# A change to a kernel

A Trainium2 kernel in raw Bass. Each change is traced through the code before it is run; then its result is given, and at the end why.

## The inputs

From the reference program:

~~~python
kernel_name = 'mk_recurrent_d1_jaxref_r4_8a5df0'
~~~

The reference program's inputs, by name, type and shape:

~~~text
L0_attn_hidden_states: float32 [8, 512, 512]
L0_attn_Wqkv_w: float32 [4096, 512]
L0_attn_Wqkv_b: float32 [4096]
L0_attn_lambda_q1: float32 [128]
L0_attn_lambda_k1: float32 [128]
L0_attn_lambda_q2: float32 [128]
L0_attn_lambda_k2: float32 [128]
L0_attn_subln_w: float32 [256]
L0_attn_out_w: float32 [512, 2048]
L0_attn_out_b: float32 [512]
L0_ffn_weight: float32 [512, 512]
L0_ffn_bias: float32 [512]
~~~

## The kernel

This version passes the check below. Parts that the changes do not touch are left out, as marked.

~~~python
import math
from collections import namedtuple
from contextlib import ExitStack
import concourse.bass as bass
from concourse import mybir
F32 = mybir.dt.float32
F16 = mybir.dt.float16
BF16 = mybir.dt.bfloat16
I32 = mybir.dt.int32
ALU = mybir.AluOpType
ACT = mybir.ActivationFunctionType
AX = mybir.AxisListType
MAX_REDUCE = bass.bass_isa.ReduceOp.max
P = 128
B, S, HID = 8, 512, 512
NT = S // P
NC = HID // P
G = 4
CH = 4096
D = 128
E = 2 * D
QC, KC, VC = 0, 16, 24
OC = 16
STEPS = 8
NS = G * STEPS
# ... lines 26 to 28 left out
HID_ROOT = math.sqrt(HID) * 1.001
EXP_MASK = 0x7F800000
X_SCALE = 16.0
# ... lines 32 to 35 left out
AHEAD = 3
PH = 4 - AHEAD
# ... lines 38 to 40 left out
QUANT_AT = {(s + ds, slot): [(k + a, op) for a, op in ops] for s, k in ((1, 0), (3, 2)) for ds, slot, ops in (
    (0, "maxima", [(0, 0), (0, 1), (0, 2), (0, 3)]),
    (0, "projected", [(0, 4), (0, 5), (1, 0), (1, 1), (1, 2), (1, 3)]),
    (1, "projected", [(1, 4), (1, 5)]))}
# ... lines 45 to 47 left out
W_STEP = STEPS
PROJ_AT = (0, 0, 1, 2, 3, 4, 6, 7)
PROJ = [("k", 0), ("k", 1), ("q", 0), ("q", 1), ("q", 2), ("q", 3), ("v", 0), ("v", 1)]
LAST_PIECES = [[(0, 1), (1, 2), (2, 3), (3, 4), (4, 6), (6, 9), (9, 12), (12, 16)], [(0, 16)]]
LAST_STEP = 3 * STEPS - 2
def schedule(has_prev, has_next):
    steps = [[] for _ in range(NS)]
    for g in (1, 2, 3):
        at = PROJ_AT if g < 3 else (0, 0, 1, 1, 2, 3, 3, 4)
        for s, (kind, j) in zip(at, PROJ):
            steps[(g - 1) * STEPS + s].append((kind, g, j))
    for k in range(NT):
# ... lines 60 to 74 stand in the diff
        pieces = [(k, p) for k in range(NT - 2) for p in range(len(LAST_PIECES[k]))]
# ... lines 76 to 82 stand in the diff
    rows = []
    for b in range(-1, B):
        steps = schedule(b > 0, b < B - 1) if b >= 0 else [PROLOGUE]
        for step in steps:
            row = []
            for kind, g, j in step:
                gate = 4 * b + j
# ... lines 90 to 101 stand in the diff
def place(n):
# ... lines 103 to 109 stand in the diff
                return f.n
    raise KeyError((kind, b, g, j))
WB = 2 * NC * G
# ... lines 113 to 120 stand in the diff
            order.append(("fill", i))
            i += 1
    return order + [("fill", m) for m in range(i, len(PROLOGUE))] + [("scores", 0)] + [("o", n) for n in range(OB)] \
        + [("ahead", 0)]
def build(nc, x_d, wqkv_d, bqkv_d, lq1_d, lk1_d, lq2_d, lk2_d, sub_d, ow_d, ob_d, fw_d, fb_d, out_d):
# ... lines 126 to 128 left out
    with ctx:
        def sb(name, shape, dt):
            return ctx.enter_context(nc.sbuf_tensor(name, shape, dt))
        def sem(name):
            return ctx.enter_context(nc.semaphore(name))
        wqkv = sb("wqkv", [P, 2, NC, CH], F16)
        wout = sb("wout", [P, 2, OC, HID], F16)
        wffn = sb("wffn", [P, NC, HID], BF16)
        xT = sb("xT", [P, 2, NC, S], F16)
        heads = sb("heads", [P, 8192], F32)
        qkv = sb("qkv", [P, 8192], F32)
        oT = heads[:].bitcast(F16).rearrange("p (c s t) -> p c s t", s=2, c=OC)
        qkv16 = qkv[:].bitcast(F16).rearrange("p (u n) -> p u n", u=2)
# ... lines 142 to 144 left out
        xin = sb("xin", [P, NT, HID], F32)
        aq = sb("aq", [P, NT, HID], BF16)
        aqT = sb("aqT", [P, NC, P], BF16)
        gate = sb("gate", [P, NT, HID], F32)
        pp = sb("pp", [P, S], F32)
        ph = sb("ph", [P, PH, 2 * S], F16)
        pT = sb("pT", [P, AHEAD, 2 * NT, P], F16)
        on = sb("on", [P, 2, 2, 2, P], F16)
        junk = sb("junk", [P, E], BF16)
        v32 = sb("v32", [P, 2, E], F32)
# ... lines 155 to 161 stand in the diff
        fbias = sb("fbias", [P, HID], F32)
# ... lines 163 to 168 stand in the diff
        amax = sb("amax", [P, G, 8], F32)
        scl = sb("scl", [P, G, 8], F32)
        bsc = sb("bsc", [P, G, 8], F32)
        ssc = sb("ssc", [P, 16], F32)
        small = sb("small", [P, 64], F32)
# ... lines 174 to 197 left out
        ps = ctx.enter_context(nc.psum_tensor("ps", [P, 8, 512], F32))
        fbank = [ps[:, 0, :], ps[:, 1, :]]
# ... lines 200 to 209 left out
        res_free = sem("res_free")
        consts = sem("consts")
# ... lines 212 to 230 left out
        pT_done = [sem(f"pT_done{u}") for u in range(AHEAD)]
# ... lines 232 to 239 left out
        fill_done = sem("fill_done")
        fill_hi = sem("fill_hi")
        fill_free = sem("fill_free")
# ... lines 243 to 247 left out
        gated = sem("gated")
        summed = sem("summed")
        stat1 = sem("stat1")
        stat2 = sem("stat2")
        veps = sem("veps")
# ... lines 253 to 258 stand in the diff
        round_done = sem("round_done")
        q_done = sem("q_done")
        block = ctx.enter_context(nc.Block())
        def wait(eng, s, value):
            if isinstance(value, int) and value <= 0:
                return
            eng.wait_ge(s, value)
        def slot(kind, n):
# ... lines 267 to 281 left out
        def _(sp):
            sp.dma_start(bnat[0:32, :], bqkv_d.rearrange("(c p) -> c p", p=P)).then_inc(ld_small, 16)
            sp.dma_start(bnat[32:34, :], sub_d.rearrange("(c p) -> c p", p=P)).then_inc(ld_small, 16)
            def load_w(n):
                c = tile_chunk(n)
                sp.dma_start(slot("w", n), wqkv_d[c * P:(c + 2) * P, :].rearrange("(a p) h -> p a h", p=P))\
                  .then_inc(ld_w[n], 16)
            sp.dma_start(xin[:], x_v[0]).then_inc(ld_x, 16)
            for n, v in enumerate((lq1_d, lk1_d, lq2_d, lk2_d)):
                sp.dma_start(lam4[:, n * D:(n + 1) * D], v.partition_broadcast(P)).then_inc(ld_lam, 16)
            for n in range(4):
                load_w(n)
            sp.dma_start(vbias[:].rearrange("p g e -> p (g e)"),
# ... lines 295 to 300 stand in the diff
            for n in range(8):
                sp.wait_ge(su_sq, n // 4 + 2)
                sp.wait_ge(su_pe, 2 * (n + 5))
                nb, half = n // 2, n % 2
                sp.dma_start(slot("o", n), ow_d[nb * P:(nb + 1) * P, half * 1024:(half + 1) * 1024]
                             .rearrange("p (a n) -> p a n", a=2)).then_inc(ld_ow[n], 16)
            def transpose_p(n):
                w = place(n)[3]
                wait(sp, ph_lo, n + 1)
                wait(sp, pv_done, n - AHEAD + 1)
                sp.dma_start_transpose(pT[:, n % AHEAD, 0:2 * w // P, :], ph[:, n % PH, 0:2 * w])\
                  .then_inc(pT_done[n % AHEAD], 16)
            def transpose_o(n):
                b, g, r, _ = place(n)
                i, h = r // 2, r % 2
                wait(sp, on_lo, n + 1)
                if b and g == 0:
                    sp.wait_ge(fill_done, fill_of("out", b, 0, i) + 1)
                c = 4 * g + 2 * h
                sp.dma_start_transpose(oT[:, c:c + 2, :, i * P:(i + 1) * P].rearrange("p c s t -> p (c s) t"),
                                       on[:, h].rearrange("p c s t -> p (c s t)")).then_inc(oT_done[h], 16)
            def residual(b, k):
                sp.dma_start(xres[:], x_v[b, :, k, :]).then_inc(ld_res, 16)
            def store(b, k):
                sp.wait_ge(summed, b * NT + k + 1)
                sp.dma_start(out_v[b, :, k, :], res[:]).then_inc(res_free, 16)
            for n in range(AHEAD - 1):
                transpose_p(n)
            for n in range(NSTEPS):
                b, s = n // NS, n % NS
                if n + AHEAD - 1 < NSTEPS:
                    transpose_p(n + AHEAD - 1)
                if n == NSTEPS - 1:
                    store(b, 0)
                    residual(b, 1)
                if n:
                    transpose_o(n - 1)
# ... lines 338 to 346 stand in the diff
                    if s < 9:
                        residual(b - 1, (s - 1) // 2)
                if b == B - 1 and s == LAST_STEP:
                    residual(b, 0)
            transpose_o(NSTEPS - 1)
            for k in range(1, NT):
                if k > 1:
                    residual(B - 1, k)
                store(B - 1, k)
            sp.wait_ge(res_free, 16 + 16 * B * NT)
        @block.tensor
        def _(pe):
            mm, tr = nc.tensor.matmul, nc.tensor.transpose
            def split3(out, pairs, start=True, stop=True):
                n = len(pairs)
                for j, ((ah, al), (bh, bl)) in enumerate(pairs):
                    mm(out, ah, bh, start=start and j == 0, stop=False)
                    mm(out, ah, bl, start=False, stop=False)
                    last = mm(out, al, bh, start=False, stop=stop and j == n - 1)
                return last
            def fill(f):
                kind, g, j = f.kind, f.g, f.j
                wait(pe, fill_free, f.n - 1)
                bank = fbank[f.n % 2]
                if kind in ("q", "k"):
                    c = chunk_of(kind, g, j)
                    ch = slice(c * P, (c + 1) * P)
                    last = split3(bank, [((wqkv[:, 0, a, ch], wqkv[:, 1, a, ch]), (xT[:, 0, a, :], xT[:, 1, a, :]))
                                         for a in range(NC)])
                elif kind == "v":
                    c = chunk_of(kind, g, 0)
                    ch = slice(c * P, (c + 2) * P)
                    for half in range(2):
                        tok = slice((2 * j + half) * P, (2 * j + half + 1) * P)
# ... lines 381 to 393 stand in the diff
                else:
                    tok = slice(j * P, (j + 1) * P)
                    pairs = [((oT[:, c, 0, tok], oT[:, c, 1, tok]), (wout[:, 0, c, :], wout[:, 1, c, :]))
                             for c in range(OC)]
                    first, end = LAST_PIECES[j][g] if kind == "last" else (0, OC)
                    heads_in = f.out // NT * (G * NT) + j + 1
                    if first < OC - 4:
                        for h in range(2):
                            pe.wait_ge(oT_done[h], 16 * (heads_in + (G - 2) * NT))
                        last = split3(bank, pairs[first:min(end, OC - 4)], start=first == 0, stop=False)
                    if end == OC:
                        for h in range(2):
                            pe.wait_ge(oT_done[h], 16 * (heads_in + (G - 1) * NT))
                        last = split3(bank, pairs[OC - 4:], start=False)
                last.then_inc(fill_done, 1)
            def scores(n):
                b, g, r, w = place(n)
                i, h = r // 2, r % 2
                if r < 2 and n >= 2:
                    pe.wait_ge(fill_free, fill_of("q", b, g, 2 * h + 1) + 1)
                wait(pe, ph_lo, n - 1)
                for m in range(2):
                    q, k = qT[g % 2], kT[g % 2]
                    tok = slice(i * P, w)
                    out = sc_ps[n % 2][:, m, 0:w]
                    qh, ql = q[:, 0, 2 * h + m, tok], q[:, 1, 2 * h + m, tok]
                    mm(out, qh, k[:, 0, m, 0:w], start=True, stop=False)
                    mm(out, qh, k[:, 1, m, 0:w], start=False, stop=False)
                    last = mm(out, ql, k[:, 0, m, 0:w], start=False, stop=True)
                last.then_inc(scores_done, 1)
            def attend(n):
                b, g, r, w = place(n)
                i, u, t = r // 2, n % 2, n % AHEAD
                if r in (0, 4):
                    pe.wait_ge(v_lo, 8 * b + 2 * g + (1 if r == 0 else 2))
                pe.wait_ge(pT_done[t], 16 * (n // AHEAD + 1))
                wait(pe, on_lo, n - 1)
# ... lines 431 to 446 stand in the diff
                if kind == "scores":
                    pe.wait_ge(fill_free, len(PROLOGUE) - 4)
                    scores(0)
                    continue
                if kind == "ahead":
                    pe.wait_ge(su_free, WB + OB)
                    pe.wait_ge(fill_free, len(PROLOGUE) - 2)
                    for a in range(1, AHEAD):
# ... lines 455 to 458 left out
                wait(pe, su_free, m - (SETUP_BANKS - 1))
                for c in range(4):
                    last = tr(setup_bank(m)[:, c * P:(c + 1) * P], slot(kind, n // 2)[:, n % 2, c * P:(c + 1) * P], ident[:])
                last.then_inc(su_pe, 1)
            for n in range(NSTEPS):
                b, s = n // NS, n % NS
# ... lines 465 to 480 stand in the diff
                fill(f)
        @block.scalar
        def _(act):
            run = nc.scalar.activation
            act.wait_ge(su_req, 1)
            run(lamv[:, 2:4], lamv[:, 0:2], ACT.Exp).then_inc(su_exp, 1)
            def square(n):
                t, a = n // 2, n % 2
                act.wait_ge(ld_w[t], 16)
                c, col = tile_chunk(t) + a, 2 * (t % 4) + a
                ins = run(wqkv[:, 0, :, c * P:(c + 1) * P], slot("w", t)[:, a, :].rearrange("p (a n) -> p a n", a=NC),
                          ACT.Square, accum_out=amax[:, t // 4, col:col + 1])
                if n % 8 == 7:
                    ins.then_inc(su_sq, 1)
            def w_high(n):
# ... lines 496 to 499 left out
                run(wqkv[:, 0, :, c * P:(c + 1) * P], setup_bank(n).rearrange("p (a n) -> p a n", a=NC),
                    ACT.Copy, scale=scl[:, t // 4, col:col + 1]).then_inc(su_hi, 1)
            def o_square(t):
                act.wait_ge(ld_ow[t], 16)
                nb, c0 = t // 2, t % 2 * 8
                ins = run(wout[:, 0, c0:c0 + 8, nb * P:(nb + 1) * P],
                          slot("o", t).rearrange("p a (c n) -> p (a c) n", n=P), ACT.Square,
# ... lines 507 to 509 left out
            def o_high(n):
                act.wait_ge(su_scale, G + 1)
                act.wait_ge(su_pe, WB + n + 1)
                nb, c0 = n // 4, n % 4 * 4
                v = setup_bank(WB + n).rearrange("p (c e n) -> p e c n", c=2, e=2)
                w = wout[:, 0, c0:c0 + 4, nb * P:(nb + 1) * P].rearrange("p (c e) n -> p e c n", e=2)
                for e in range(2):
                    last = run(w[:, e], v[:, e], ACT.Copy, scale=subs[:, e:e + 1])
                last.then_inc(su_hi, 1)
            def fill(f):
                kind, g, j, n = f.kind, f.g, f.j, f.n
                bank = fbank[n % 2]
                if kind in ("q", "k"):
# ... lines 523 to 532 stand in the diff
                elif kind == "ffn":
                    act.wait_ge(fill_free, n + 1)
                    wait(act, gate_done, f.gate)
                    wait(act, v_lo, f.v)
                    run(t2, gate[:, j, :], ACT.Tanh, scale=0.5).then_inc(tanh_done, 1)
            def exps(n):
                u, w = n % 2, place(n)[3]
                wait(act, eps_done, n - 5)
                for a, m in enumerate((1, 0)):
                    act.wait_ge(max_done, 2 * n + a + 1)
                    sc = sc_ps[u][:, m, 0:w]
                    if m == 0:
                        wait(act, comb_done, n)
                    run(sc if m else pp[:, 0:w], sc, ACT.Exp, bias=ebias[:, u, m:m + 1], scale=-1.0,
                        accum_out=psum_l[:, n % 6, m:m + 1]).then_inc(exp_done, 1)
            def p_hi(n):
                u, w = n % 2, place(n)[3]
                act.wait_ge(comb_done, n + 1)
                if n >= PH:
                    act.wait_ge(pT_done[(n - PH) % AHEAD], 16 * ((n - PH) // AHEAD + 1))
                run(ph[:, n % PH, 0:w], sc_ps[u][:, 1, 0:w], ACT.Copy, scale=sigma).then_inc(ph_hi, 1)
            def square_o(n):
                act.wait_ge(pv_done, n + 1)
                run(junk[:], o_ps[n % 2], ACT.Square, scale=SQ_SCALE, accum_out=sumsq[:, n % 2:n % 2 + 1])\
                    .then_inc(sq_done, 1)
            def normalised(n):
                h = n % 2
                act.wait_ge(norm_done, n + 1)
# ... lines 561 to 567 stand in the diff
                    fill(FIRST[n])
                elif kind == "w":
                    if n >= WB - 8:
                        o_square(n - (WB - 8))
                    elif n % 8 < 4:
                        for a in range(2):
                            square(n // 8 * 8 + 8 + 2 * (n % 8) + a)
                    w_high(n)
                elif kind == "scores":
                    exps(0)
                elif kind == "ahead":
                    for a in range(1, AHEAD):
                        p_hi(a - 1)
                        exps(a)
                else:
                    o_high(n)
            def layer_norm(k, n):
                act.wait_ge(centred, n + 1)
                run(xin[:, k, :], xin[:, k, :], ACT.Identity, scale=rstd[:, n % NT, 1:2], bias=rstd[:, n % NT, 2:3])\
# ... lines 587 to 596 stand in the diff
                    exps(n + AHEAD)
                for f in PLAN[n]:
# ... lines 599 to 604 stand in the diff
        def _(dve):
            ts, tt, stt = nc.vector.tensor_scalar, nc.vector.tensor_tensor, nc.vector.scalar_tensor_tensor
            links = [0]
            def link(ins):
# ... lines 609 to 611 left out
            def power_scale(out, value, power, done=None):
                link(ts(value, value, 2.0 ** -30, None, ALU.max))
                link(ts(value.bitcast(I32), value.bitcast(I32), EXP_MASK, None, ALU.bitwise_and))
                last = ts(out.bitcast(I32), value.bitcast(I32), -1.0, float((254 + power) << 23), ALU.mult, ALU.add)
                if done is not None:
                    last.then_inc(done, 1)
                    last = nc.vector.memset(apart, 0.0)
                link(last)
            def quantise(op, src, q1, q2, out, n):
# ... lines 621 to 625 left out
                if op == 0:
                    wait(dve, round_done, n)
                    ts(q1.bitcast(I32), src.bitcast(I32), EXP_MASK, None, ALU.bitwise_and).then_inc(q_link, 1)
                elif op == 1:
                    nc.vector.tensor_reduce(out=am[:, 0, :], in_=blk(src), axis=AX.X, op=ALU.max,
                                            apply_absolute_value=True).then_inc(q_link, 1)
                elif op == 2:
                    wait(dve, q_link, base + 2)
                    ts(bits[:, 1, :], bits[:, 0, :], EXP_MASK, None, ALU.bitwise_and).then_inc(q_link, 1)
                    wait(dve, q_link, base + 3)
                    ts(bits[:, 2, :], bits[:, 1, :], float(ROUND - (2 << 23)), None, ALU.add).then_inc(q_link, 1)
                elif op == 3:
                    wait(dve, q_link, base + 4)
                    stt(out=blk(q1.bitcast(I32)), in0=blk(q1.bitcast(I32)), scalar=float(ROUND),
                        in1=wide(bits[:, 2, :]), op0=ALU.add, op1=ALU.max).then_inc(step_done, 1)
                elif op == 4:
                    wait(dve, round_done, n + 1)
                    stt(out=blk(q2), in0=wide(am[:, 1, :]), scalar=1.5, in1=blk(q2), op0=ALU.mult,
                        op1=ALU.min).then_inc(q_link, 1)
                else:
                    wait(dve, q_link, base + 5)
                    stt(out=blk(out), in0=wide(am[:, 1, :]), scalar=-1.5, in1=blk(q2), op0=ALU.mult,
                        op1=ALU.max).then_inc(q_done, 1)
            dve.wait_ge(su_bT, 1)
            link(nc.vector.tensor_copy(bT, ps[:, 7, 0:34]))
            for c0, c1, col in ((KC, 8, 0), (QC, 16, 2), (VC, 8, 6)):
                last = nc.vector.tensor_copy(bgrp[:, :, col:col + c1 // G],
                                             bT[:, c0:c0 + c1].rearrange("p (g c) -> p g c", g=G))
            link(last)
            link(stt(out=babs, in0=bgrp, scalar=-1.0, in1=bgrp, op0=ALU.mult, op1=ALU.max))
            def scales(g):
# ... lines 657 to 661 left out
                ts(bsc[:, g, :], bgrp[:, g, :], X_SCALE, None, ALU.mult)
                s4 = ssc[:, 4 * g:4 * g + 4]
                for m in range(4):
                    tt(s4[:, m:m + 1], scl[:, g, 2 + m:3 + m], scl[:, g, m % 2:m % 2 + 1], ALU.mult)
                ts(vbias[:, g, :], vbias[:, g, :], scl[:, g, 6:7], X_SCALE, ALU.mult, ALU.mult)
# ... lines 667 to 672 left out
            def w_low(n):
# ... lines 674 to 676 left out
                stt(out=wqkv[:, 1, :, c * P:(c + 1) * P], in0=setup_bank(n).rearrange("p (a n) -> p a n", a=NC),
                    scalar=scl[:, t // 4, col:col + 1], in1=wqkv[:, 0, :, c * P:(c + 1) * P],
                    op0=ALU.mult, op1=ALU.subtract).then_inc(su_free, 1)
            def o_bound():
                dve.wait_ge(su_sq, G + 1)
# ... lines 682 to 684 left out
            def o_scales():
                dve.wait_ge(su_red, G + 1)
                link(tt(otmp[:, 4:5], otmp[:, 2:3], otmp[:, 3:4], ALU.mult))
                power_scale(otmp[:, 5:6], otmp[:, 4:5], 14)
                ts(subs, bT[:, 32:34], otmp[:, 5:6], 1.0 - LAMBDA_INIT, ALU.mult, ALU.mult).then_inc(su_scale, 1)
                link(nc.vector.reciprocal(otmp[:, 6:7], otmp[:, 5:6]))
                ts(obias[:], obias[:], 0.5, None, ALU.mult)
                link(ts(cout, otmp[:, 6:7], 0.5 / ON_SCALE, None, ALU.mult))
            def o_low(n):
# ... lines 694 to 698 left out
                for e in range(2):
                    last = stt(out=w[1][:, e], in0=v[:, e], scalar=subs[:, e:e + 1], in1=w[0][:, e],
                               op0=ALU.mult, op1=ALU.subtract)
                last.then_inc(su_free, 1)
            dve.wait_ge(ld_lam, 64)
            for m in range(2):
                last = tt(lam2[:, m * D:(m + 1) * D], lam4[:, 2 * m * D:(2 * m + 1) * D],
                          lam4[:, (2 * m + 1) * D:(2 * m + 2) * D], ALU.mult)
            link(last)
            nc.vector.tensor_reduce(out=lamv[:, 0:2], in_=lam2[:, 0:2 * D].rearrange("p (m d) -> p m d", m=2),
                                    axis=AX.X, op=ALU.add).then_inc(su_req, 1)
            def lambdas():
                dve.wait_ge(su_exp, 1)
                link(tt(lamv[:, 4:5], lamv[:, 2:3], lamv[:, 3:4], ALU.subtract))
                link(ts(lamv[:, 5:6], lamv[:, 4:5], LAMBDA_INIT, None, ALU.add))
                link(ts(neglam, lamv[:, 5:6], -1.0, None, ALU.mult))
                link(tt(lamv[:, 6:7], lamv[:, 5:6], neglam, ALU.max))
                link(ts(lamv[:, 7:8], lamv[:, 6:7], float(S), 1.0, ALU.mult, ALU.add))
                power_scale(sigma, lamv[:, 7:8], 14)
            def layer_norm(k, n, loaded):
                wait(dve, xn_done, n - NT + 1)
                if k == 0:
                    wait(dve, ld_x, loaded)
                nc.vector.bn_stats(stats[:, n % NT, :], xin[:, k, :]).then_inc(stat1, 1)
                wait(dve, stat1, n + 1)
                nc.vector.memset(apart, 0.0)
                nc.vector.bn_aggr(mv[:, n % NT, :], stats[:, n % NT, :]).then_inc(stat2, 1)
            def quantise_x(b, k, op):
                if (k, op) == (0, 0):
                    wait(dve, v_lo, STEPS * b + 2)
                    wait(dve, gate_done, b * NT)
                quantise(op, xin[:, k, :], t2 if b else res[:], xin[:, k, :], aq[:, k, :], b * NT + k + (NT if b else 0))
            def quantise_w(k, op):
                if (k, op) == (0, 0):
                    dve.wait_ge(ld_fw, 16)
                quantise(op, gate[:, k, :], res[:], xres[:], gate[:, k, :].bitcast(BF16)[:, 0:HID], NT + k)
            def fill(f):
                kind, g, j, n = f.kind, f.g, f.j, f.n
                bank = fbank[n % 2]
                if kind in ("q", "k"):
                    dve.wait_ge(fill_hi, f.hi + 1)
# ... lines 740 to 765 stand in the diff
                    tt(gate[:, j, :], bank, fbias[:], ALU.add).then_inc(fill_free, 1)
                elif kind == "last" and LAST_PIECES[j][g][1] < OC:
                    dve.wait_ge(fill_done, n + 1)
                    nc.vector.memset(apart, 0.0).then_inc(fill_free, 1)
                else:
                    dve.wait_ge(fill_done, n + 1)
                    dve.wait_ge(res_free, 16 * (f.out + 1))
                    stt(out=res[:], in0=bank, scalar=cout, in1=obias[:], op0=ALU.mult, op1=ALU.add)\
                        .then_inc(fill_free, 1)
            def maxima(n, m):
                b, g, r, w = place(n)
                u = n % 2
                dve.wait_ge(scores_done, n + 1)
                c = 4 * g + 2 * (r % 2) + m
                sc = sc_ps[u][:, m, 0:w]
                nc.vector.tensor_tensor_reduce(sc, sc, mask[:, S - w:S], ssc[:, c:c + 1], BIG, ALU.add, ALU.min,
                                               ebias[:, u, m:m + 1]).then_inc(max_done, 1)
            def combine(n):
                u, w = n % 2, place(n)[3]
                dve.wait_ge(coef_done, n + 1)
                stt(out=sc_ps[u][:, 1, 0:w], in0=sc_ps[u][:, 1, 0:w], scalar=coef[:, u:u + 1], in1=pp[:, 0:w],
                    op0=ALU.mult, op1=ALU.add).then_inc(comb_done, 1)
            def p_lo(n):
                u, w = n % 2, place(n)[3]
                dve.wait_ge(ph_hi, n + 1)
                stt(out=ph[:, n % PH, w:2 * w], in0=sc_ps[u][:, 1, 0:w], scalar=sigma, in1=ph[:, n % PH, 0:w],
                    op0=ALU.mult, op1=ALU.subtract).then_inc(ph_lo, 1)
            def normalised_lo(n):
                h = n % 2
                dve.wait_ge(on_hi, n + 1)
                stt(out=on[:, h, :, 1, :], in0=o_ps[h].rearrange("p (c t) -> p c t", c=2),
                    scalar=norm[:, n % 6, 1:2], in1=on[:, h, :, 0, :], op0=ALU.mult, op1=ALU.subtract)\
                    .then_inc(on_lo, 1)
            for k in range(NT):
                layer_norm(k, k, 16)
                if k == 0:
                    lambdas()
# ... lines 803 to 808 stand in the diff
                if kind == "fill":
                    fill(FIRST[n])
                    if n == len(PROLOGUE) - 2:
                        o_bound()
                elif kind == "scores":
                    maxima(0, 1)
                    maxima(0, 0)
                elif kind == "ahead":
                    for a in range(1, AHEAD):
                        combine(a - 1)
                        maxima(a, 1)
                        p_lo(a - 1)
                        maxima(a, 0)
                elif kind == "w":
                    if n % 8 == 0:
                        scales(n // 8)
                    w_low(n)
                else:
                    if n == 0:
                        o_scales()
                    o_low(n)
            def prepare(b, s, slot):
                for k, op in QUANT_AT.get((s, slot), ()):
                    quantise_x(b, k, op)
                if b == 0 and W_STEP <= s < W_STEP + NT and slot != "projected":
                    for op in range(4) if slot == "maxima" else range(4, QUANT):
                        quantise_w(s - W_STEP, op)
                for k in NORM_AT.get(s, ()) if slot == "projected" and b + 1 < B else ():
# ... lines 837 to 849 stand in the diff
                    normalised_lo(n - 1)
                for f in PLAN[n]:
# ... lines 852 to 871 stand in the diff
                                    base=0, pattern=[[-1, P]], channel_multiplier=1).then_inc(consts, 1)
# ... lines 873 to 879 stand in the diff
                wait(pool, q_added, n + 1)
                pt(q2, q2, q1, ALU.subtract).then_inc(round_done, 1)
            def root(n):
                m, r = mv[:, n % NT, :], rstd[:, n % NT, :]
                wait(pool, stat2, n + 1)
                pt(r[:, 0:1], m[:, 1:2], eps, ALU.add).then_inc(veps, 1)
                wait(pool, veps, n + 1)
                pt(r[:, 1:2], r[:, 0:1], minushalf, ALU.pow).then_inc(rstd_done, 1)
                wait(pool, rstd_done, n + 1)
                nc.gpsimd.tensor_scalar(r[:, 2:3], m[:, 0:1], r[:, 1:2], minusone, ALU.mult, ALU.mult).then_inc(centred, 1)
# ... lines 890 to 894 left out
            def bounds(g):
# ... lines 896 to 899 left out
                link(pt(b, b, root_hid.broadcast_to([P, 8]), ALU.mult))
# ... lines 901 to 905 left out
            for g in range(1, G):
                bounds(g)
            def round_x(b, k):
                round_off(xin[:, k, :], t2 if b else res[:], xin[:, k, :], b * NT + k + (NT if b else 0))
            def v_low(g, j, nv):
                pool.wait_ge(v_hi, nv + 1)
                pt(vv[g % 2][:, 1, 2 * j:2 * j + 2, :], v32[:], vv[g % 2][:, 0, 2 * j:2 * j + 2, :],
                   ALU.subtract).then_inc(v_lo, 1)
# ... lines 914 to 918 left out
            def gating(f):
                pool.wait_ge(tanh_done, f.gate + 1)
                pt(t2, t2, one.broadcast_to([P, HID]), ALU.add).then_inc(tanh_one, 1)
                pool.wait_ge(tanh_one, f.gate + 1)
                pt(gate[:, f.j, :], t2, gate[:, f.j, :], ALU.mult).then_inc(gate_done, 1)
            def finish(f):
                pool.wait_ge(fill_free, f.n + 1)
                pt(res[:], res[:], gate[:, f.j, :], ALU.mult).then_inc(gated, 1)
                pool.wait_ge(gated, f.out + 1)
                pool.wait_ge(ld_res, (f.out + 1) * 16)
                pt(res[:], res[:], xres[:], ALU.add).then_inc(summed, 1)
            def eps_of(n):
# ... lines 931 to 935 left out
                nc.gpsimd.tensor_scalar(coef[:, n % 2:n % 2 + 1], recip[:], l1, neglam, ALU.mult, ALU.mult)\
                  .then_inc(coef_done, 1)
                wait(pool, on_lo, n - 5)
                nc.gpsimd.tensor_scalar(nr[:, 0:1], l1, l1, eg[:, g:g + 1], ALU.mult, ALU.mult).then_inc(eps_done, 1)
# ... lines 940 to 977 left out
def kernel(**inputs):
# ... lines 979 to 984 left out
    for name in _INS:
        a = _np.ascontiguousarray(inputs[name])
        arrays[f"in_{name}"] = a
        args.append(nc.dram_tensor(f"in_{name}", a.shape, _mybir.dt.from_np(a.dtype), kind="ExternalInput").ap())
    args.append(nc.dram_tensor("out_x", (B, S, HID), F32, kind="ExternalOutput").ap())
# ... lines 990 to 992 left out
~~~

## The check

Each version is built for the chip and then run in the instruction-level simulator with its race detector on. The run must end, and the outputs must be finite and agree with the reference within bounds. A version can fail by a data race, a semaphore race, a deadlock, NaN or inf, wrong values, a read of memory that it has not written, or a refusal by the build. The simulator fills memory that was never written with NaN and refuses most reads of bytes that still belong to an earlier tile. The race detector takes semaphore waits and drains, with what follows from them, as order. Queue order serves between TensorE's matmuls and transposes, except in the row-tile case below; on another engine it does not order a compute instruction's write after an earlier compute instruction's read, whatever the distance. It also counts as data races, when nothing orders them, two engines on one PSUM bank and 32-partition quadrant, reads included; two matmuls from different row tiles of one tiling mode into one bank and quadrant; and two Pool instructions in which different Q7 cores both read or both write the same 16 partitions, the cores being counted from each operand's start partition. A wait on an engine's compute instruction covers its earlier compute instructions. Most reads of SBUF or PSUM bytes last written under another tensor's name are refused, padding included.

## Change 1, to the kernel above

~~~diff
--- before.py
+++ after.py
@@ -60,15 +60,9 @@
         if has_prev:
             steps[2 * k + 1].append(("out", 0, k))
         first = FFN_STEP + k if has_next else LAST_STEP + 2 * k
-        steps[first].append(("aT", 0, k))
         steps[first + 1].append(("ffn", 0, k))
-    if not has_prev:
-        for k in range(NT):
-            steps[W_STEP + 2 + k].insert(0, ("wT", 0, k))
     if has_next:
         last = 3 * STEPS
-        for k in range(NT):
-            steps[last - NT + k].append(("xT", 0, k))
         for s, (kind, j) in zip(PROJ_AT, PROJ):
             steps[last + s].append((kind, 0, j))
     else:
@@ -76,7 +70,9 @@
         for s, (k, p) in enumerate(pieces):
             steps[LAST_STEP + s].insert(0, ("last", p, k))
     return steps
-PROLOGUE = [("xT", 0, k) for k in range(NT)] + [(kind, 0, j) for kind, j in PROJ]
+PROLOGUE = [(kind, 0, j) for kind, j in PROJ]
+X_SPLIT = {16: 0, 18: 1, 21: 2, 22: 3}
+X_TURN = {21: (0, 1), 22: (2,), 23: (3,)}
 Fill = namedtuple("Fill", "kind g j n hi v ffn gate out")
 def plan():
     n = hi = v = ffn = 0
@@ -90,12 +86,13 @@
                 out = 4 * b + (j if kind == "last" else j - NT)
                 row.append(Fill(kind, g, j, n, hi, v, ffn, gate, out))
                 n += 1
-                hi += kind in ("q", "k", "xT")
+                hi += kind in ("q", "k")
                 v += kind == "v"
                 ffn += kind == "ffn"
             rows.append(row)
     return rows[0], rows[1:], n
 FIRST, PLAN, FILLS = plan()
+LAST_FFN = [-1] + [f.n for row in PLAN for f in row if f.kind == "ffn"]
 assert len(FIRST) % 2 == 0
 END = [Fill("out", 0, k, FILLS + k - (NT - 2), 0, 0, 0, 0, (B - 1) * NT + k) for k in (NT - 2, NT - 1)]
 NSTEPS = B * NS
@@ -103,7 +100,7 @@
     return n // NS, n % NS // STEPS, n % STEPS, (n % STEPS // 2 + 1) * P
 def fill_of(kind, b, g, j):
     rows = [FIRST, *PLAN]
-    lo = max(0, b * NS + 1 - (NS // 4 if g == 0 and kind in ("q", "k", "v", "xT") else 0) - (NT if kind == "xT" else 0))
+    lo = max(0, b * NS + 1 - (NS // 4 if g == 0 and kind in ("q", "k", "v") else 0))
     for row in rows[lo:lo + NS + NS // 4]:
         for f in row:
             if (f.kind, f.g, f.j) == (kind, g, j):
@@ -113,8 +110,8 @@
 OB = OC * HID // 512
 SETUP_BANKS = 4
 def setup_order():
-    order = [("w", n) for n in range(8)] + [("fill", i) for i in range(NT)]
-    i = NT
+    order = [("w", n) for n in range(8)]
+    i = 0
     for n in range(8, WB):
         order.append(("w", n))
         if n % 3 == 2 and n >= 14:
@@ -155,7 +152,6 @@
         res = sb("res", [P, HID], F32)
         xres = sb("xres", [P, HID], F32)
         ident = sb("ident", [P, P], F32)
-        identb = sb("identb", [P, P], BF16)
         mask = sb("mask", [P, S], BF16)
         vbias = sb("vbias", [P, G, E], F32)
         obias = sb("obias", [P, HID], F32)
@@ -163,6 +159,7 @@
         bnat = v32[0:34, 0, 0:P]
         lam4, lam2 = pp, v32[:, 1, :]
         t2 = v32[:].rearrange("p a e -> p (a e)")
+        xh = [t[:].bitcast(F16).rearrange("p (s h) -> p s h", s=2) for t in (res, xres)]
         spare = pT[:, 1, :, :].rearrange("p c t -> p (c t)").bitcast(F32)
         bT = spare[:, 0:34]
         babs, bgrp, bound = [spare[:, 64 + 32 * t:96 + 32 * t].rearrange("p (g c) -> p g c", g=G) for t in range(3)]
@@ -253,6 +250,11 @@
         rstd_done = sem("rstd_done")
         centred = sem("centred")
         xn_done = sem("xn_done")
+        xh_hi = sem("xh_hi")
+        xh_lo = sem("xh_lo")
+        xT_done = [sem(f"xT_done{u}") for u in range(2)]
+        aT_done = sem("aT_done")
+        wT_done = sem("wT_done")
         q_link = sem("q_link")
         step_done = sem("step_done")
         q_added = sem("q_added")
@@ -295,6 +297,13 @@
                          bqkv_d[VC * P:CH].partition_broadcast(P)).then_inc(ld_bias, 16)
             sp.dma_start(obias[:], ob_d.partition_broadcast(P)).then_inc(ld_bias, 16)
             sp.dma_start(fbias[:], fb_d.partition_broadcast(P)).then_inc(ld_bias, 16)
+            def transpose_x(n):
+                k = n % NT
+                sp.wait_ge(xh_lo, n + 1)
+                sp.dma_start_transpose(xT[:, :, :, k * P:(k + 1) * P].rearrange("p s a t -> p (s a) t"),
+                                       xh[n % 2].rearrange("p s h -> p (s h)")).then_inc(xT_done[n % 2], 16)
+            for k in range(NT):
+                transpose_x(k)
             for n in range(4, 16):
                 load_w(n)
             sp.dma_start(gate[:], fw_d.rearrange("(k p) h -> p k h", p=P)).then_inc(ld_fw, 16)
@@ -338,9 +347,23 @@
                 if s == X_STEP and b + 1 < B:
                     sp.wait_ge(q_done, b * NT + 2 * NT if b else NT)
                     sp.dma_start(xin[:], x_v[b + 1]).then_inc(ld_x, 16)
+                if b == 0 and W_STEP < s <= W_STEP + NT:
+                    k = s - W_STEP - 1
+                    sp.wait_ge(q_done, NT + k + 1)
+                    sp.dma_start_transpose(wffn[:, :, k * P:(k + 1) * P], gate[:, k, :].bitcast(BF16)[:, 0:HID])\
+                      .then_inc(wT_done, 16)
+                for k in X_TURN.get(s, ()) if b + 1 < B else ():
+                    if k == 0:
+                        sp.wait_ge(fill_done, fill_of("v", b, G - 1, 1) + 1)
+                    transpose_x((b + 1) * NT + k)
+                for f in PLAN[n + 1] if n + 1 < NSTEPS else ():
+                    if f.kind == "ffn":
+                        sp.wait_ge(q_done, b * NT + (NT if b else 0) + f.j + 1)
+                        wait(sp, fill_done, LAST_FFN[f.gate] + 1)
+                        sp.dma_start_transpose(aqT[:], aq[:, f.j, :]).then_inc(aT_done, 16)
                 if s == 0 and b:
-                    if b == 1:
-                        sp.wait_ge(q_done, 2 * NT)
+                    for u in range(2):
+                        sp.wait_ge(xT_done[u], 16 * (b + 1) * NT // 2)
                     residual(b - 1, 0)
                 if b and s in (3, 5, 7, 9):
                     store(b - 1, (s - 3) // 2)
@@ -381,13 +404,6 @@
                         last = split3(bank[:, half * E:(half + 1) * E],
                                       [((xT[:, 0, a, tok], xT[:, 1, a, tok]), (wqkv[:, 0, a, ch], wqkv[:, 1, a, ch]))
                                        for a in range(NC)])
-                elif kind == "xT":
-                    for a in range(NC):
-                        last = tr(bank[:, a * P:(a + 1) * P], xin[:, j, a * P:(a + 1) * P], ident[:])
-                elif kind in ("aT", "wT"):
-                    src = aq[:, j, :] if kind == "aT" else gate[:, j, :].bitcast(BF16)
-                    for a in range(NC):
-                        last = tr(bank.bitcast(BF16)[:, a * P:(a + 1) * P], src[:, a * P:(a + 1) * P], identb[:])
                 elif kind == "ffn":
                     for a in range(NC):
                         last = mm(bank, aqT[:, a, :], wffn[:, a, :], start=a == 0, stop=a == NC - 1)
@@ -431,16 +447,15 @@
                 v = vv[g % 2]
                 split3(o_ps[u], [((pT[:, t, k, :], pT[:, t, i + 1 + k, :]), (v[:, 0, k, :], v[:, 1, k, :]))
                                  for k in range(i + 1)]).then_inc(pv_done, 1)
-            pe.wait_ge(consts, 12)
+            pe.wait_ge(consts, 10)
             pe.wait_ge(ld_small, 32)
             tr(ps[:, 7, 0:34], bnat, ident[0:34, 0:34]).then_inc(su_bT, 1)
             pe.wait_ge(su_link, 1)
             for kind, n in setup_order():
                 if kind == "fill":
-                    if n < NT:
-                        pe.wait_ge(xn_done, n + 1)
-                    elif n == NT:
-                        pe.wait_ge(fill_free, NT)
+                    if n == 0:
+                        for u in range(2):
+                            pe.wait_ge(xT_done[u], 16 * NT // 2)
                         pe.wait_ge(su_free, 8)
                     fill(FIRST[n])
                     continue
@@ -465,16 +480,12 @@
                 if n + AHEAD < NSTEPS:
                     scores(n + AHEAD)
                 for f in PLAN[n]:
-                    if f.kind == "xT":
-                        pe.wait_ge(xn_done, (b + 1) * NT + f.j + 1)
-                    elif f.kind == "k" and f.g == 0 and f.j == 0:
-                        pe.wait_ge(fill_free, fill_of("xT", b + 1, 0, NT - 1) + 1)
-                    elif f.kind == "aT":
-                        pe.wait_ge(q_done, b * NT + (NT if b else 0) + f.j + 1)
-                    elif f.kind == "wT":
-                        pe.wait_ge(q_done, NT + f.j + 1)
+                    if f.kind == "k" and f.g == 0 and f.j == 0:
+                        for u in range(2):
+                            pe.wait_ge(xT_done[u], 16 * (b + 2) * NT // 2)
                     elif f.kind == "ffn":
-                        pe.wait_ge(fill_free, fill_of("aT", b, 0, f.j) + 1)
+                        pe.wait_ge(wT_done, 16 * NT)
+                        pe.wait_ge(aT_done, 16 * (f.gate + 1))
                     fill(f)
                 attend(n)
             for f in END:
@@ -523,10 +534,6 @@
                     act.wait_ge(fill_done, n + 1)
                     run(dst(kind, g, j, 0), bank, ACT.Identity, bias=bsc[:, g, scol(kind, g, j):scol(kind, g, j) + 1])\
                         .then_inc(fill_hi, 1)
-                elif kind == "xT":
-                    act.wait_ge(fill_done, n + 1)
-                    run(xT[:, 0, :, j * P:(j + 1) * P], bank.rearrange("p (a n) -> p a n", a=NC),
-                        ACT.Copy, scale=X_SCALE).then_inc(fill_hi, 1)
                 elif kind == "v":
                     act.wait_ge(fill_free, n + 1)
                     run(vv[g % 2][:, 0, 2 * j:2 * j + 2, :], v32[:], ACT.Copy).then_inc(v_hi, 1)
@@ -561,7 +568,19 @@
                 wait(act, oT_done[h], 16 * (n // 2))
                 run(on[:, h, :, 0, :], o_ps[h].rearrange("p (c t) -> p c t", c=2), ACT.Copy,
                     scale=norm[:, n % 6, 1:2]).then_inc(on_hi, 1)
-            for n in range(8):
+            def x_hi(n):
+                act.wait_ge(xn_done, n + 1)
+                if n >= 2:
+                    act.wait_ge(xT_done[n % 2], 16 * (n // 2))
+                if n % NT == 0 and n:
+                    act.wait_ge(res_free, 16 + 16 * (n - NT))
+                    act.wait_ge(q_done, 2 * NT)
+                run(xh[n % 2][:, 0, :], xin[:, n % NT, :], ACT.Copy, scale=X_SCALE).then_inc(xh_hi, 1)
+            for n in range(4):
+                square(n)
+            for k in range(NT):
+                x_hi(k)
+            for n in range(4, 8):
                 square(n)
             for kind, n in setup_order():
                 if kind == "fill":
@@ -587,10 +606,13 @@
                     .then_inc(xn_done, 1)
             for n in range(NSTEPS):
                 b, s = n // NS, n % NS
-                if n:
+                late = n and any(f.kind == "out" for f in PLAN[n - 1])
+                if n and not late:
                     square_o(n - 1)
                 if n + AHEAD - 1 < NSTEPS:
                     p_hi(n + AHEAD - 1)
+                if late:
+                    square_o(n - 1)
                 if n:
                     normalised(n - 1)
                 if n + AHEAD < NSTEPS:
@@ -599,6 +621,8 @@
                     fill(f)
                 for k in NORM_AT.get(s, ()) if b + 1 < B else ():
                     layer_norm(k, (b + 1) * NT + k)
+                if s in X_SPLIT and b + 1 < B:
+                    x_hi((b + 1) * NT + X_SPLIT[s])
             square_o(NSTEPS - 1)
             normalised(NSTEPS - 1)
         @block.vector
@@ -740,26 +764,12 @@
                     c = scol(kind, g, j)
                     stt(out=dst(kind, g, j, 1), in0=bank, scalar=bsc[:, g, c:c + 1], in1=dst(kind, g, j, 0),
                         op0=ALU.add, op1=ALU.subtract).then_inc(fill_free, 1)
-                elif kind == "xT":
-                    dve.wait_ge(fill_hi, f.hi + 1)
-                    tok = slice(j * P, (j + 1) * P)
-                    stt(out=xT[:, 1, :, tok], in0=bank.rearrange("p (a n) -> p a n", a=NC), scalar=X_SCALE,
-                        in1=xT[:, 0, :, tok], op0=ALU.mult, op1=ALU.subtract).then_inc(fill_free, 1)
                 elif kind == "v":
                     dve.wait_ge(fill_done, n + 1)
                     wait(dve, v_lo, f.v)
                     wait(dve, gate_done, f.ffn)
                     tt(v32[:], bank.rearrange("p (a e) -> p a e", a=2),
                        vbias[:, g, :].unsqueeze(1).broadcast_to([P, 2, E]), ALU.add).then_inc(fill_free, 1)
-                elif kind == "aT":
-                    dve.wait_ge(fill_done, n + 1)
-                    nc.vector.tensor_copy(aqT[:].rearrange("p a n -> p (a n)"), bank.bitcast(BF16)[:, 0:HID])\
-                        .then_inc(fill_free, 1)
-                elif kind == "wT":
-                    dve.wait_ge(fill_done, n + 1)
-                    nc.vector.tensor_copy(wffn[:, :, j * P:(j + 1) * P],
-                                          bank.bitcast(BF16)[:, 0:HID].rearrange("p (a n) -> p a n", a=NC))\
-                        .then_inc(fill_free, 1)
                 elif kind == "ffn":
                     dve.wait_ge(fill_done, n + 1)
                     wait(dve, gated, f.gate - NT + 1)
@@ -803,6 +813,12 @@
                 dve.wait_ge(rstd_done, k + 1)
                 ts(xin[:, k, :], xin[:, k, :], mv[:, k, 0:1], rstd[:, k, 1:2], ALU.subtract, ALU.mult)\
                     .then_inc(xn_done, 1)
+            def x_lo(n):
+                dve.wait_ge(xh_hi, n + 1)
+                stt(out=xh[n % 2][:, 1, :], in0=xin[:, n % NT, :], scalar=X_SCALE, in1=xh[n % 2][:, 0, :],
+                    op0=ALU.mult, op1=ALU.subtract).then_inc(xh_lo, 1)
+            for k in range(NT):
+                x_lo(k)
             dve.wait_ge(ld_bias, 48)
             dve.wait_ge(res_free, 16)
             for kind, n in setup_order():
@@ -837,13 +853,18 @@
                     layer_norm(k, (b + 1) * NT + k, (b + 2) * 16)
             for n in range(NSTEPS):
                 b, s = n // NS, n % NS
+                late = [f for f in PLAN[n - 1] if f.kind == "out"] if n else []
                 if n + AHEAD - 1 < NSTEPS:
                     combine(n + AHEAD - 1)
-                if n + AHEAD < NSTEPS:
+                if n + AHEAD < NSTEPS and not late:
                     maxima(n + AHEAD, 1)
                 if n + AHEAD - 1 < NSTEPS:
                     p_lo(n + AHEAD - 1)
+                for f in late:
+                    fill(f)
                 if n + AHEAD < NSTEPS:
+                    if late:
+                        maxima(n + AHEAD, 1)
                     maxima(n + AHEAD, 0)
                 prepare(b, s, "maxima")
                 if n:
@@ -852,20 +873,18 @@
                     if f.kind != "out":
                         fill(f)
                 prepare(b, s, "projected")
-                for f in PLAN[n]:
-                    if f.kind == "out":
-                        fill(f)
-                prepare(b, s, "end")
+                if s in X_SPLIT and b + 1 < B:
+                    x_lo((b + 1) * NT + X_SPLIT[s])
             normalised_lo(NSTEPS - 1)
             for f in END:
                 fill(f)
         @block.gpsimd
         def _(pool):
             pt = nc.gpsimd.tensor_tensor
-            for m in (ident, identb, mask):
+            for m in (ident, mask):
                 nc.gpsimd.memset(m[:], 0.0).then_inc(consts, 1)
-            pool.wait_ge(consts, 3)
-            for m in (ident, identb):
+            pool.wait_ge(consts, 2)
+            for m in (ident,):
                 nc.gpsimd.affine_select(out=m[:], in_=m[:], compare_op=ALU.not_equal, fill=1.0, base=0,
                                         pattern=[[-1, P]], channel_multiplier=1).then_inc(consts, 1)
             nc.gpsimd.affine_select(out=mask[:, S - P:S], in_=mask[:, S - P:S], compare_op=ALU.is_ge, fill=MASKED,
@@ -873,7 +892,7 @@
             for v, value in ((eps, EPS), (minushalf, -0.5), (half, 0.5), (root_hid, HID_ROOT), (one, 1.0), (minusone, -1.0)):
                 nc.gpsimd.memset(v, value).then_inc(consts, 1)
             nc.gpsimd.memset(res[:], 0.0).then_inc(res_free, 16)
-            pool.wait_ge(consts, 12)
+            pool.wait_ge(consts, 10)
             def round_off(src, q1, q2, n):
                 wait(pool, step_done, n + 1)
                 pt(q2, src, q1, ALU.add).then_inc(q_added, 1)
~~~

### Trace

1. The hunks, in order.
 - `schedule` drops the "aT", "wT" and "xT" fills. PROLOGUE falls from 12 to 8 entries, `X_SPLIT`, `X_TURN` and `LAST_FFN` are new, and `hi` counts only q/k.
 - `fill_of` and `setup_order` lose their xT cases.
 - `identb` goes. `xh` is new: F16 views of `res` and `xres`. Six semaphores are added.
 - SP gains transposes for xT, wffn and aqT.
 - PE loses the identity transposes and waits on `xT_done`, `wT_done` and `aT_done`.
 - ACT gains `x_hi` and a late `square_o`.
 - DVE gains `x_lo`. Its "out" fill moves to the next step.
 - Pool sets up two masks instead of three.

2. Constants on Pool: two memsets, one ident select, one mask select and six values make 10. PE and Pool both wait for 10, and the selects wait for 2. The count matches.

3. Prologue fills. In `setup_order` fills follow n = 14, 17, 20, 23, 26, 29, so i reaches 6, and fills 6 and 7 come after. Scores wait for `len(PROLOGUE) - 4` = 4, which is k0, k1, q0, q1. "ahead" waits for 6, all the q fills. `o_bound` falls at n = 6, after `w` has supplied the o squares. Fill 0 waits for `su_free` 8 and both `xT_done` at 32. Bank parity holds because 8 is even.

4. First writer of `xh[0]`. Does ACT `x_hi(0)` race Pool's `memset(res[:], 0.0)`? It waits `xn_done` 1. DVE gives that after `rstd_done` 1, and Pool's root comes after the memset in its queue. A wait on an engine's compute instruction covers its earlier compute instructions, so the write is ordered. `x_lo` waits `xh_hi`, SP waits `xh_lo`, and both halves are written under the name `res` or `xres`.

5. Reuse of xh. `x_hi(2)` waits `xT_done[0]` 16 and `x_hi(3)` waits `xT_done[1]` 16. Transposes of one parity are therefore serial, and increments of two DMAs cannot mix on one semaphore. The Trainium skill's DMA page warns of exactly that for two DMAs in flight on one semaphore.

6. Shapes. The xT transpose reads `[P, 1024]` with chunk s*4+a. The destination `(s a)` has even stride S, since s steps NC*S. Element [p, s, a, t] gets token t, column a*P+p, as the old bank gave. wffn and aqT take four chunks likewise. All are 2-byte, 128-partition and issued from SP, so one transpose stream exists, as the DMA page asks.

7. Does quantisation at b = 0 overwrite `res` while setup transposes read it? `quantise_x(0, 0, 0)` waits `v_lo` 2. That follows PE v fills behind `xT_done` 32 on both. `quantise_w` follows, so `xres` is covered too.

8. Next batch, b = 0. `x_hi(4)` at s = 16 waits `xT_done[0]` 32, `res_free` 16 and `q_done` 8. The last value covers the four x and four w quantisations. For b = 3, `x_hi(16)` waits `res_free` 16+16*12 = 208, which is the memset plus stores of batches 0 to 2. The last of those is issued at s = 9, and each store follows `summed`, so reads of `xres` are finished. `xh[1]` is covered by the same ACT wait.

9. Circular wait around 21? `x_hi(6)` needs `xT_done[0]` 48, from `transpose_x(4)` at SP step 21. That transpose needs `xh_lo` 5 (s = 16) and the v(3,1) fill at step 20. Before it SP needs `ph_lo` through step 21's p_lo and `on_lo` through `normalised_lo(20)`, both earlier in DVE's step 21 than `x_lo(6)`. ACT has issued `p_hi(23)` and `normalised(20)` before its own wait. No cycle. `x_hi(7)` at 22 needs transpose 5, issued at 21. Transpose 7 at SP 23 needs `x_lo(7)` at 22. The k fill at 24 waits 16*(b+2)*2 = 64 for b = 0, which is four transposes per parity.

10. Overwriting xT: the last reader for batch b is v(3,1) at step 20, and SP waits for its fill number plus one, which covers earlier fills. Overwriting xin: the DVE quantise chain follows `x_lo`, which waited for ACT. The X_STEP load waits for that `q_done`. Closed.

11. wffn: SP issues at s = 9..12 with `q_done` 5..8, quantised at 8..11. Old wT sat at 10..13 ahead of the ffn fills in PE order, so ffn cannot be at or before 12. PE waits `wT_done` 64, the full total. `gate` is rewritten by DVE only after an ffn matmul, hence after those reads.

12. aqT: SP at step n serves the ffn in `PLAN[n + 1]`. `LAST_FFN[f.gate]` is the previous ffn's fill number, and -1 for gate 0. With consecutive ffn steps SP waits for PE's fill of step n, whose operands SP issued at n-1. PE does not need SP's n+1. At the last batch, ffn at 23, 25, 27, 29 is served at 22, 24, 26, 28. Is `aq` rewritten early? `quantise_x(b+1, 0, 0)` waits `gate_done` for all gates of b, behind `aT_done`.

13. Late "out". The out of row 1 is drained by DVE at step 2, after `combine(4)` and `p_lo(4)`. It is last in its row, so `fill_free` order is kept. PE's second following fill waits for it while DVE needs `fill_done` from PE's row 1 and scores already issued. Store 0 is at SP step 3. ACT's moved `square_o` still precedes `normalised`, and `p_hi` touches other banks.

14. Could Pool's `finish` at step n precede the coefficient that `combine(n + 3)` needs at DVE step n+1? Then both would hang. Pool's loop is among the left-out lines. The same holds for whether Pool runs `bounds(0)` before the roots, since `square(4..7)` now follows `x_hi`. `NORM_AT` must also have k = 0 by step 16. Nothing printed contradicts a safe order for the three.

15. Batch edge: at s = 0, b = 1 SP waits `xT_done` 16*2*4/2 = 64 on both before loading `xres`. It replaces the `q_done` wait, which `x_hi(4)` already made. The DVE out fill is behind PE's wait at step 24.

16. Forecast: no printed line yields a fault. The riskiest new access is `x_hi` writing over `res`/`xres`, closed by `res_free` 16+16*(n-NT), `q_done` 8 and `xT_done`. The remaining doubt is a hang through Pool's unseen order.

Verdict before the run: it passes the check (chance of passing: 75 in 100).

### Result

The version deadlocked.

~~~text
DeadlockException: Deadlock detected!
simulate(): machine quiescent with 54 timeline(s) still parked — deadlock:
  core 0 I-12876: parked on SemWait { wait: SyncWait { sync_type: semaphore, id: 148, ant_name: Some("comb_done"), wait_mode: sem_ge_imm, wait_value: Some(13), wait_reg: None }, receive_overhead_ns: 4 }
  core 0 I-163: parked on SemWait { wait: SyncWait { sync_type: semaphore, id: 160, ant_name: Some("on_lo"), wait_mode: sem_ge_imm, wait_value: Some(9), wait_reg: None }, receive_overhead_ns: 0 }
  core 0 I-17593: parked on SemWait { wait: SyncWait { sync_type: semaphore, id: 185, ant_name: Some("q_link"), wait_mode: sem_ge_imm, wait_value: Some(27), wait_reg: None }, receive_overhead_ns: 7 }
[cut]
~~~

## Trying a fix

The last printed line says a wait for `q_link` 27 never ends. Each tile adds five counts (ops 0 and 1, two in op 2, one in op 4), so 27 is `base + 2` of tile 5: op 2 of `quantise_w(1, ...)` at step 9. Before it the four x tiles gave 20, ops 0 to 2 of w tile 0 gave 4, and ops 0 and 1 of tile 1 gave 2: 26. Op 4 of tile 0 is missing. `prepare` runs ops 4 and 5 of w only in a slot neither "maxima" nor "projected"; the change deleted `prepare(b, s, "end")` along with the moved "out" fill. DVE stops before `normalised_lo(8)` and `combine(12)`, hence `on_lo` 9 and `comb_done` 13. Restoring the call supplies both ops and `q_done` 5 to 8; running them in "maxima" would stall DVE earlier for Pool. The list is cut.

~~~diff
--- before.py
+++ after.py
@@ -876,4 +876,5 @@
                 if s in X_SPLIT and b + 1 < B:
                     x_lo((b + 1) * NT + X_SPLIT[s])
+                prepare(b, s, "end")
             normalised_lo(NSTEPS - 1)
             for f in END:
~~~

With ops 4 and 5 at the end of steps 8 to 11, `q_link` reaches 25 before tile 5 starts, and `q_done` reaches 5 to 8 for SP's wffn transposes at 9 to 12 and for `x_hi(4)`. The call does nothing at other steps, and "out" stays moved. No space is added. The remaining risk is what the early hang hid: Pool's left-out order around `finish`, or a race in the later reuse of `xh`. Those traced as closed where printed. Chance of passing: 77 in 100.

The patched version stopped with an error in the simulator.

~~~text
RuntimeError: I-12047: start=False matmul into ps outside an open accumulation group in that PSUM bank (none started, already stopped, or the data belongs to another group): missing start=True?
~~~

### A second try, on top of the first

The first fault is gone; the build of the order no longer hangs there, and one that it hid shows. Only split pieces of "last" open a group in one fill and continue it with `start=False` in a later one, and `fill` picks `fbank[f.n % 2]`. Before the change rows 22 to 29 of the last batch held two fills each, a piece and an "aT" or "ffn", so all eight pieces kept one parity. Without "aT", row 22 holds one fill: piece 0 is fill n, piece 1 fill n + 1, in the other bank, where no group is open. A repair must leave exactly one fill between pieces. Four "ffn" fills separate five pieces, so five are placed at 22, 24, 26, 28 and, after the "ffn", 29; token tile 1 stays at 30.

~~~diff
--- before.py
+++ after.py
@@ -49,5 +49,5 @@
 PROJ_AT = (0, 0, 1, 2, 3, 4, 6, 7)
 PROJ = [("k", 0), ("k", 1), ("q", 0), ("q", 1), ("q", 2), ("q", 3), ("v", 0), ("v", 1)]
-LAST_PIECES = [[(0, 1), (1, 2), (2, 3), (3, 4), (4, 6), (6, 9), (9, 12), (12, 16)], [(0, 16)]]
+LAST_PIECES = [[(0, 3), (3, 6), (6, 9), (9, 12), (12, 16)], [(0, 16)]]
 LAST_STEP = 3 * STEPS - 2
 def schedule(has_prev, has_next):
@@ -69,5 +69,5 @@
         pieces = [(k, p) for k in range(NT - 2) for p in range(len(LAST_PIECES[k]))]
         for s, (k, p) in enumerate(pieces):
-            steps[LAST_STEP + s].insert(0, ("last", p, k))
+            steps[LAST_STEP + min(2 * s, s + 3)].append(("last", p, k))
     return steps
 PROLOGUE = [(kind, 0, j) for kind, j in PROJ]
~~~

The order becomes piece, ffn, piece, ffn, up to piece 4, then tile 1: pieces share one bank and ffn fills take the other. PE's wait for `fill_free` n - 1 still drains each bank's last user, and END alternates on. Outputs 0 and 1 keep steps 29 and 30, so SP's stores keep their places. In row 29 the ffn now comes before the final piece; Pool's left-out loop must accept that order. That, or another fault at the tail, is the remaining risk. Chance of passing: 75 in 100.

The patched version passed the check.

The run confirms that both faults are gone in the simulator; it was not run on a chip. Both patches cure. The second gives up the eight-piece split of the last batch for five. "A repair must leave exactly one fill between pieces" holds only while the bank is `fbank[f.n % 2]`: with none or two between, the next piece takes the other bank, and with three, the middle fill would write over the open sum in the pieces' bank. Choosing the bank apart from `f.n` in PE's and DVE's `fill` is another place to mend. No run tested the second patch's two hunks singly.

## Why change 1 failed

First fault: a wait for a count ends only if the code still issues every increment it counts. The rule comes from the code: `slot != "projected"` together with `range(4) if slot == "maxima" else range(4, QUANT)` leaves ops 4 and 5 of w to a third slot. The "end" call supplied it before the change. The Trainium skill's page on debugging hangs lists unsatisfiable semaphore waits as a cause, so a chip would hang too (not run).

Second fault: a matmul without the start flag continues a sum only in the bank where its group was opened. The Trainium skill's PSUM page says that such a matmul adds where the written-bit is set and overwrites where it is clear. In another bank it therefore cannot continue the group; a chip would be expected to give wrong sums without an error (not run). Two fills in each of steps 22 to 29 kept these pieces in one bank before, with the other fills in the other bank.

The trace in hindsight. Step 1 lists DVE's late "out" but omits the deleted `prepare(b, s, "end")`, and no later step visits it. Step 11 then assumes "`q_done` 5..8, quantised at 8..11", and step 8 also counts on complete w quantisations. Evaluating `slot != "projected"` together with `range(4) if slot == "maxima" else range(4, QUANT)` against the remaining calls would have shown that ops 4 and 5 of w are never issued. Steps 14 and 16 placed the doubt in Pool instead, and step 16's "no printed line yields a fault" is false.

Step 3 took bank parity as settled "because 8 is even", which covers the prologue alone, and no step recounted it for the last batch. From step 22, "last" pieces take relative fill numbers 0, 1, 3, 4, 6, 7, 9, 10, with ffn at 2, 5, 8, 11, so `fbank[f.n % 2]` spreads the pieces over both banks. The hang hid this until the second run. In the patched version pieces take 0, 2, 4, 6, 8 and ffn 1, 3, 5, 7.

To carry over. When a change deletes a call that selects work by a slot name, list for each remaining call which ops its conditions still admit, and recount the semaphores those ops feed. When fills are removed, recount any bank chosen by fill parity across an accumulation split over several fills.
